# Start-up pipeline of the first group's tiles: a second buffer for the full-precision q/k rows, and a new interleaving of tile 0 and tile 1 with the last batch's scaling and quantising on ScalarE and VectorE

A Trainium2 kernel in raw Bass, reviewed for correctness before it was run.

## The reference

~~~python
import numpy as np
import jax
import jax.numpy as jnp
def _softmax(x, axis=-1):
    return jax.nn.softmax(x, axis=axis)
def _gelu(x):
    return jax.nn.gelu(x, approximate=True)
def _silu(x):
    return jax.nn.silu(x)
def _sigmoid(x):
    return jax.nn.sigmoid(x)
def _layernorm(x, axis=-1, eps=1e-05):
    m = jnp.mean(x, axis=axis, keepdims=True)
    v = jnp.var(x, axis=axis, keepdims=True)
    return (x - m) / jnp.sqrt(v + eps)
def _scatter_add(tgt, idx, src, axis=0):
    return tgt.at[idx].add(src)
def _segment_sum(src, seg, n):
    return jax.ops.segment_sum(src, seg, n)
kernel_name = 'mk_xattn_ffn_d1_seqx_r4_aa7a8a'
def setup_inputs(seed: int=0):
    np.random.seed(seed)
    _w = jnp.asarray
    def _rec_inputs():
        import jax
        import jax.numpy as jnp
        _rk = jax.random.key(seed)
        x = -4.161e-06 + 1 * jax.random.normal(jax.random.fold_in(_rk, 1), (4, 512, 512), jnp.float32)
        _lenS = 512 - jax.random.randint(jax.random.fold_in(_rk, 7), (4,), 0, max(1, 512 // 4) + 1, jnp.int32)
        _lenS2 = 512 - jax.random.randint(jax.random.fold_in(_rk, 8), (4,), 0, max(1, 512 // 4) + 1, jnp.int32)
        _ctx_2048P = jax.random.normal(jax.random.fold_in(_rk, 11), (4, 16, 512), jnp.float32)
        _ctx_2048c = jax.random.dirichlet(jax.random.fold_in(_rk, 511), 0.3 * jnp.ones((16,), jnp.float32), (4, 512))
        _ctx_2048t = jnp.einsum('bsk,bkd->bsd', _ctx_2048c, _ctx_2048P)
        _ctx_2048t = _ctx_2048t * jax.lax.rsqrt(jnp.mean(jnp.square(_ctx_2048t)) + 1e-12) * 0.953939
        ctx_2048 = -0.000192764 + 0.999654 * (_ctx_2048t + 0.3 * jax.random.normal(jax.random.fold_in(_rk, 611), (4, 512, 512), jnp.float32))
        return (x, ctx_2048)
    x, ctx_2048 = _rec_inputs()
    def _L0_xattn_setup():
        import jax, jax.numpy as jnp
        import numpy as np
        FP8_MAX = 448.0
        EPS = 1e-05
        def _fp8_roundtrip(x):
            return x.astype(jnp.float8_e4m3fn).astype(jnp.float32)
        def _div_clamp_fp8(x, scale):
            y = jnp.clip(x.astype(jnp.float32) / scale, -FP8_MAX, FP8_MAX)
            y = y.astype(jnp.bfloat16).astype(jnp.float32)
            return _fp8_roundtrip(y)
        def _ln(x, w, b):
            mu = jnp.mean(x, axis=-1, keepdims=True)
            var = jnp.mean(jnp.square(x - mu), axis=-1, keepdims=True)
            return (x - mu) * jax.lax.rsqrt(var + EPS) * w + b
        def _fp8_linear_pertensor(x, wq, w_scale, in_scale):
            xq = _div_clamp_fp8(x, in_scale)
            return jnp.einsum('bsi,oi->bso', xq * in_scale, wq) * w_scale
        def _gqa(q, k, v):
            scale = 1.0 / np.sqrt(q.shape[-1])
            scores = jnp.einsum('bsghd,btgd->bghst', q, k) * scale
            p = jax.nn.softmax(scores, axis=-1)
            return jnp.einsum('bghst,btgd->bsghd', p, v)
        key = jax.random.key(seed)
        ks = jax.random.split(key, 8)
        B, S, SC, H, NH, G, D = (2, 512, 128, 512, 16, 8, 128)
        def qw(k, out_f, in_f):
            w = jax.random.normal(k, (out_f, in_f), jnp.float32) * 0.02
            sc = jnp.max(jnp.abs(w)) / FP8_MAX
            return (_fp8_roundtrip(w / sc), sc.astype(jnp.float32))
        wq, wq_s = qw(ks[0], NH * D, H)
        wqx, wqx_s = qw(ks[1], NH * D, H)
        wk, wk_s = qw(ks[2], G * D, H)
        wv, wv_s = qw(ks[3], G * D, H)
        wproj, wp_s = qw(ks[4], H, 2 * NH * D)
        return {'hidden_states': jax.random.normal(ks[5], (B, S, H), jnp.float32), 'cond': jax.random.normal(ks[6], (B, SC, H), jnp.float32), 'ln_w': jnp.ones((H,), jnp.float32), 'ln_b': jnp.zeros((H,), jnp.float32), 'wq': wq, 'wq_scale': wq_s, 'q_in_scale': jnp.full((H,), 0.05, jnp.float32), 'wqx': wqx, 'wqx_scale': wqx_s, 'qx_in_scale': jnp.full((H,), 0.05, jnp.float32), 'wk': wk, 'wk_scale': wk_s, 'k_in_scale': jnp.full((H,), 0.05, jnp.float32), 'wv': wv, 'wv_scale': wv_s, 'v_in_scale': jnp.full((H,), 0.05, jnp.float32), 'w_kv_x': jax.random.normal(ks[7], (2 * G * D, H), jnp.float32) * 0.02, 'qln_w': jnp.ones((D,), jnp.float32), 'qln_b': jnp.zeros((D,), jnp.float32), 'kln_w': jnp.ones((D,), jnp.float32), 'kln_b': jnp.zeros((D,), jnp.float32), 'qxln_w': jnp.ones((D,), jnp.float32), 'qxln_b': jnp.zeros((D,), jnp.float32), 'kxln_w': jnp.ones((D,), jnp.float32), 'kxln_b': jnp.zeros((D,), jnp.float32), 'wproj': wproj, 'proj_w_scale': wp_s, 'proj_in_scale': jnp.asarray(0.05, jnp.float32), 'proj_smooth': jnp.full((2 * NH * D,), 0.05, jnp.float32)}
    _L0_xattn_all = _L0_xattn_setup()
    _L0_xattn_in = {k: v for k, v in _L0_xattn_all.items() if k in ('ln_w', 'ln_b', 'wq', 'wq_scale', 'q_in_scale', 'wqx', 'wqx_scale', 'qx_in_scale', 'wk', 'wk_scale', 'k_in_scale', 'wv', 'wv_scale', 'v_in_scale', 'w_kv_x', 'qln_w', 'qln_b', 'kln_w', 'kln_b', 'qxln_w', 'qxln_b', 'kxln_w', 'kxln_b', 'wproj', 'proj_w_scale', 'proj_in_scale', 'proj_smooth')}
    del _L0_xattn_all
    def _L0_ffn_setup():
        import jax, jax.numpy as jnp
        import numpy as np
        DIM = 512
        HID = 1408
        ZERO_POINT = 128.0
        def _qlinear(x, wq, scale):
            W = (wq.astype(jnp.float32) - ZERO_POINT) * scale[:, None]
            return jnp.einsum('bsd,hd->bsh', x, W)
        key = jax.random.key(seed)
        ks = jax.random.split(key, 7)
        B, S = (4, 512)
        sg = jax.random.uniform(ks[1], (HID,)) * (0.02 / np.sqrt(DIM)) + 0.0001
        su = jax.random.uniform(ks[3], (HID,)) * (0.02 / np.sqrt(DIM)) + 0.0001
        sd = jax.random.uniform(ks[5], (DIM,)) * (0.02 / np.sqrt(HID)) + 0.0001
        return {'x': jax.random.normal(ks[0], (B, S, DIM), dtype=jnp.float32), 'wq_gate': jax.random.randint(ks[2], (HID, DIM), 0, 64, dtype=jnp.int32), 's_gate': sg, 'wq_up': jax.random.randint(ks[4], (HID, DIM), 0, 64, dtype=jnp.int32), 's_up': su, 'wq_down': jax.random.randint(ks[6], (DIM, HID), 0, 64, dtype=jnp.int32), 's_down': sd}
    _L0_ffn_all = _L0_ffn_setup()
    _L0_ffn_in = {k: v for k, v in _L0_ffn_all.items() if k in ('wq_gate', 's_gate', 'wq_up', 's_up', 'wq_down', 's_down')}
    del _L0_ffn_all
    return {'x': x, 'ctx_2048': ctx_2048, 'L0_xattn_ln_w': _L0_xattn_in['ln_w'], 'L0_xattn_ln_b': _L0_xattn_in['ln_b'], 'L0_xattn_wq': _L0_xattn_in['wq'], 'L0_xattn_wq_scale': _L0_xattn_in['wq_scale'], 'L0_xattn_q_in_scale': _L0_xattn_in['q_in_scale'], 'L0_xattn_wqx': _L0_xattn_in['wqx'], 'L0_xattn_wqx_scale': _L0_xattn_in['wqx_scale'], 'L0_xattn_qx_in_scale': _L0_xattn_in['qx_in_scale'], 'L0_xattn_wk': _L0_xattn_in['wk'], 'L0_xattn_wk_scale': _L0_xattn_in['wk_scale'], 'L0_xattn_k_in_scale': _L0_xattn_in['k_in_scale'], 'L0_xattn_wv': _L0_xattn_in['wv'], 'L0_xattn_wv_scale': _L0_xattn_in['wv_scale'], 'L0_xattn_v_in_scale': _L0_xattn_in['v_in_scale'], 'L0_xattn_w_kv_x': _L0_xattn_in['w_kv_x'], 'L0_xattn_qln_w': _L0_xattn_in['qln_w'], 'L0_xattn_qln_b': _L0_xattn_in['qln_b'], 'L0_xattn_kln_w': _L0_xattn_in['kln_w'], 'L0_xattn_kln_b': _L0_xattn_in['kln_b'], 'L0_xattn_qxln_w': _L0_xattn_in['qxln_w'], 'L0_xattn_qxln_b': _L0_xattn_in['qxln_b'], 'L0_xattn_kxln_w': _L0_xattn_in['kxln_w'], 'L0_xattn_kxln_b': _L0_xattn_in['kxln_b'], 'L0_xattn_wproj': _L0_xattn_in['wproj'], 'L0_xattn_proj_w_scale': _L0_xattn_in['proj_w_scale'], 'L0_xattn_proj_in_scale': _L0_xattn_in['proj_in_scale'], 'L0_xattn_proj_smooth': _L0_xattn_in['proj_smooth'], 'L0_ffn_wq_gate': _L0_ffn_in['wq_gate'], 'L0_ffn_s_gate': _L0_ffn_in['s_gate'], 'L0_ffn_wq_up': _L0_ffn_in['wq_up'], 'L0_ffn_s_up': _L0_ffn_in['s_up'], 'L0_ffn_wq_down': _L0_ffn_in['wq_down'], 'L0_ffn_s_down': _L0_ffn_in['s_down']}
def reference(x, ctx_2048, L0_xattn_ln_w, L0_xattn_ln_b, L0_xattn_wq, L0_xattn_wq_scale, L0_xattn_q_in_scale, L0_xattn_wqx, L0_xattn_wqx_scale, L0_xattn_qx_in_scale, L0_xattn_wk, L0_xattn_wk_scale, L0_xattn_k_in_scale, L0_xattn_wv, L0_xattn_wv_scale, L0_xattn_v_in_scale, L0_xattn_w_kv_x, L0_xattn_qln_w, L0_xattn_qln_b, L0_xattn_kln_w, L0_xattn_kln_b, L0_xattn_qxln_w, L0_xattn_qxln_b, L0_xattn_kxln_w, L0_xattn_kxln_b, L0_xattn_wproj, L0_xattn_proj_w_scale, L0_xattn_proj_in_scale, L0_xattn_proj_smooth, L0_ffn_wq_gate, L0_ffn_s_gate, L0_ffn_wq_up, L0_ffn_s_up, L0_ffn_wq_down, L0_ffn_s_down):
    import jax
    import jax.numpy as jnp
    def _L0_xattn_ref(hidden_states, cond, ln_w, ln_b, wq, wq_scale, q_in_scale, wqx, wqx_scale, qx_in_scale, wk, wk_scale, k_in_scale, wv, wv_scale, v_in_scale, w_kv_x, qln_w, qln_b, kln_w, kln_b, qxln_w, qxln_b, kxln_w, kxln_b, wproj, proj_w_scale, proj_in_scale, proj_smooth):
        import jax, jax.numpy as jnp
        import numpy as np
        FP8_MAX = 448.0
        EPS = 1e-05
        def _fp8_roundtrip(x):
            return x.astype(jnp.float8_e4m3fn).astype(jnp.float32)
        def _div_clamp_fp8(x, scale):
            y = jnp.clip(x.astype(jnp.float32) / scale, -FP8_MAX, FP8_MAX)
            y = y.astype(jnp.bfloat16).astype(jnp.float32)
            return _fp8_roundtrip(y)
        def _ln(x, w, b):
            mu = jnp.mean(x, axis=-1, keepdims=True)
            var = jnp.mean(jnp.square(x - mu), axis=-1, keepdims=True)
            return (x - mu) * jax.lax.rsqrt(var + EPS) * w + b
        def _fp8_linear_pertensor(x, wq, w_scale, in_scale):
            xq = _div_clamp_fp8(x, in_scale)
            return jnp.einsum('bsi,oi->bso', xq * in_scale, wq) * w_scale
        def _gqa(q, k, v):
            scale = 1.0 / np.sqrt(q.shape[-1])
            scores = jnp.einsum('bsghd,btgd->bghst', q, k) * scale
            p = jax.nn.softmax(scores, axis=-1)
            return jnp.einsum('bghst,btgd->bsghd', p, v)
        b, s, _ = hidden_states.shape
        sc = cond.shape[1]
        d = qln_w.shape[0]
        nh = wq.shape[0] // d
        g = wk.shape[0] // d
        hpg = nh // g
        ln_out = _ln(hidden_states, ln_w, ln_b)
        q = _fp8_linear_pertensor(ln_out, wq, wq_scale, q_in_scale).reshape(b, s, g, hpg, d)
        q = _ln(q, qln_w, qln_b)
        k = _fp8_linear_pertensor(ln_out, wk, wk_scale, k_in_scale).reshape(b, s, g, d)
        k = _ln(k, kln_w, kln_b)
        v = _fp8_linear_pertensor(ln_out, wv, wv_scale, v_in_scale).reshape(b, s, g, d)
        core = _gqa(q, k, v).reshape(b, s, nh * d)
        qx = _fp8_linear_pertensor(ln_out, wqx, wqx_scale, qx_in_scale).reshape(b, s, g, hpg, d)
        qx = _ln(qx, qxln_w, qxln_b)
        kvx = jnp.einsum('bsi,oi->bso', cond, w_kv_x)
        kx, vx = jnp.split(kvx, 2, axis=-1)
        kx = _ln(kx.reshape(b, sc, g, d), kxln_w, kxln_b)
        vx = vx.reshape(b, sc, g, d)
        xout = _gqa(qx, kx, vx).reshape(b, s, nh * d)
        cat = jnp.concatenate([core, xout], axis=-1)
        catq = _div_clamp_fp8(cat, proj_smooth)
        return jnp.einsum('bsi,oi->bso', catq, wproj) * (proj_in_scale * proj_w_scale)
    def _L0_ffn_ref(x, wq_gate, s_gate, wq_up, s_up, wq_down, s_down):
        import jax, jax.numpy as jnp
        import numpy as np
        DIM = 512
        HID = 1408
        ZERO_POINT = 128.0
        def _qlinear(x, wq, scale):
            W = (wq.astype(jnp.float32) - ZERO_POINT) * scale[:, None]
            return jnp.einsum('bsd,hd->bsh', x, W)
        gate = _qlinear(x, wq_gate, s_gate)
        gate = jax.nn.silu(gate)
        up = _qlinear(x, wq_up, s_up)
        return _qlinear(gate * up, wq_down, s_down)
    x = x + _L0_xattn_ref(_layernorm(x, axis=-1), ctx_2048, L0_xattn_ln_w, L0_xattn_ln_b, L0_xattn_wq, L0_xattn_wq_scale, L0_xattn_q_in_scale, L0_xattn_wqx, L0_xattn_wqx_scale, L0_xattn_qx_in_scale, L0_xattn_wk, L0_xattn_wk_scale, L0_xattn_k_in_scale, L0_xattn_wv, L0_xattn_wv_scale, L0_xattn_v_in_scale, L0_xattn_w_kv_x, L0_xattn_qln_w, L0_xattn_qln_b, L0_xattn_kln_w, L0_xattn_kln_b, L0_xattn_qxln_w, L0_xattn_qxln_b, L0_xattn_kxln_w, L0_xattn_kxln_b, L0_xattn_wproj, L0_xattn_proj_w_scale, L0_xattn_proj_in_scale, L0_xattn_proj_smooth)
    x = x + _L0_ffn_ref(_layernorm(x, axis=-1), L0_ffn_wq_gate, L0_ffn_s_gate, L0_ffn_wq_up, L0_ffn_s_up, L0_ffn_wq_down, L0_ffn_s_down)
    return x
_drawn_inputs = setup_inputs
def setup_inputs(seed=0):
    import zlib
    import numpy as np
    out = dict(_drawn_inputs(seed))
    spreads = {'L0_xattn_ln_w': (1.0, 0.6),
     'L0_xattn_ln_b': (0.0, 0.1),
     'L0_xattn_q_in_scale': (0.05000000074505806, 0.6),
     'L0_xattn_qx_in_scale': (0.05000000074505806, 0.6),
     'L0_xattn_k_in_scale': (0.05000000074505806, 0.6),
     'L0_xattn_v_in_scale': (0.05000000074505806, 0.6),
     'L0_xattn_qln_w': (1.0, 0.6),
     'L0_xattn_qln_b': (0.0, 0.8),
     'L0_xattn_kln_w': (1.0, 0.6),
     'L0_xattn_kln_b': (0.0, 0.8),
     'L0_xattn_qxln_w': (1.0, 0.6),
     'L0_xattn_qxln_b': (0.0, 0.692),
     'L0_xattn_kxln_w': (1.0, 0.6),
     'L0_xattn_kxln_b': (0.0, 0.8),
     'L0_xattn_proj_smooth': (0.05000000074505806, 0.2)}
    factors = {'L0_ffn_s_up': 2.936, 'L0_ffn_s_down': 3.076}
    for name, (base, spread) in spreads.items():
        noise = np.random.default_rng([zlib.crc32(name.encode()), seed]).standard_normal(out[name].shape)
        drawn = base * np.exp(spread * noise) if base else spread * noise
        out[name] = jnp.asarray(drawn.astype(out[name].dtype))
    for name, factor in factors.items():
        out[name] = (out[name] * factor).astype(out[name].dtype)
    return out
~~~

## The kernel before

This version passed the check below.

Parts that the change does not touch are left out, as marked.

~~~python
from contextlib import ExitStack
import numpy as np
import concourse.bass as bass
from concourse import mybir
F32 = mybir.dt.float32
BF16 = mybir.dt.bfloat16
I16 = mybir.dt.int16
I32 = mybir.dt.int32
ALU = mybir.AluOpType
ACT = mybir.ActivationFunctionType
AX_X = mybir.AxisListType.X
P = 128
B, T, DM = 4, 512, 512
NTOK = B * T
G, D = 8, 128
HPG = 2
NH = G * HPG
CH = DM // P
TT = T // P
HID = 1408
HC = HID // P
SETS = 4
GW = 8 * D
STAGE_SIZE = 4 * DM
HEADS = 2 * HPG
UNITS = HEADS * TT
TILES = 2 * TT
EPS = 1e-5
FP8_MAX = 448.0
EXPONENT = 0x7F80
MIN_BINADE = 2.0 ** -6
KEEP4 = 24.0
FREE = 1
W_FREE = 2
Y_FREE = 2
QUANT_STEPS = 4
QUANT_FREE = 2 * QUANT_STEPS
Z_FREE = 2 * 2
COLS = {}
# ... lines 40 to 43 left out
NCOLS = sum(n for _, n in COLS.values())
def block_kernel(nc, x, ctx_t, w_group, w_proj, w_gate, w_up, w_down, cols, s_down, out):
# ... lines 46 to 49 left out
    heads_dram = nc.dram_tensor("quantised_heads", (B, G, P, HEADS * T), BF16, kind="Internal").ap()
    stack = ExitStack()
    with stack:
        def sb(name, shape, dt):
            return stack.enter_context(nc.sbuf_tensor(name, shape, dt))
        def psum(name):
            return stack.enter_context(nc.psum_tensor(name, [P, 512], F32))
        def sem(name):
            return stack.enter_context(nc.semaphore(name))
# ... lines 59 to 83 left out
        class Carve:
            def __init__(self, region):
                self.region, self.at = region, 0
            def __call__(self, shape, dt):
                n = int(np.prod(shape)) * (2 if dt in (F32, I32) else 1)
                v = self.region[:, self.at:self.at + n]
                self.at += n
                if dt != BF16:
                    v = v.bitcast(dt)
                if len(shape) == 1:
                    return v
                names = "abcde"[:len(shape)]
                return v.rearrange(f"p ({' '.join(names)}) -> p {' '.join(names)}",
                                   **{k: s for k, s in zip(names[1:], shape[1:])})
        def c_(name, i=0, n=1):
            at = COLS[name][0] + i
            return col[:, at:at + n]
        carve = Carve(wide)
        xq = carve([SETS, CH, NTOK], BF16)
        ctx_hi = carve([CH, NTOK], BF16)
        ctx_lo = carve([CH, NTOK], BF16)
        PART, PAR = CH * GW, 2 * CH * GW
# ... lines 106 to 119 left out
        x_in = carve([2, TT, DM], F32)
        z1 = carve([TT, DM], F32)
        z2 = carve([TT, DM], F32)
        y4 = carve([2, SETS * T], BF16)
        mag4 = carve([2, SETS * T], BF16)
        sum4 = carve([2, SETS * T], BF16)
        ctx_raw = carve([NTOK], F32)
        rscale = mag4[:, 0, 0:2 * SETS * CH].bitcast(F32)
        carve = Carve(local)
        qk_hi = carve([2, 2, 3, T], BF16)
        qk_lo = carve([2, 2, 3, T], BF16)
        v_hi = carve([2, 2, TT, D], BF16)
        v_lo = carve([2, 2, TT, D], BF16)
        pt_hi = carve([2, TT, T], BF16)
        pt_lo = carve([2, TT, T], BF16)
        heads = carve([HEADS, T], BF16)
        y = carve([2, T], BF16)
        mag = carve([T], BF16)
        summed = carve([T], BF16)
        p_exp = carve([2, T], F32)
        p_norm = carve([2, T], F32)
        sq = carve([3 * D], F32)
        qn = carve([2, 3 * D], F32)
        qk_full = carve([3 * D], F32)
        carve = Carve(local)
        x1 = carve([2 * TT * DM], F32)
        z3 = carve([TT, DM], F32)
        y_out = carve([2, DM], F32)
        sdown = carve([DM], F32)
        h_hi = carve([HC, T], BF16)
        h_lo = carve([HC, T], BF16)
        zt_hi = carve([CH, T], BF16)
        zt_lo = carve([CH, T], BF16)
        ps_s = [psum(f"ps_s{i}") for i in range(2)]
        ps_pt = [psum(f"ps_pt{i}") for i in range(2)]
        ps_pj = [psum(f"ps_pj{i}") for i in range(2)]
        ps_qt = psum("ps_qt")
        ps_o = psum("ps_o")
        ps_up = [ps_qt, ps_o]
        EARLY_BANKS = [*ps_pj, ps_qt]
        START_BANKS = [*ps_pj, *ps_s]
        def raw(c):
            return w_raw[:, bass.ds((c % 2) * GW, GW)]
        waited_act = sem("waited_act")
        waited_dve = sem("waited_dve")
        cols_in = sem("cols_in")
        ident_zero = sem("ident_zero")
        ones_set = sem("ones_set")
        const_ready = sem("const_ready")
# ... lines 169 to 176 left out
        ln_z = sem("ln_z")
        zt_done = sem("zt_done")
        y4_done = sem("y4_done")
        quant_step = sem("quant_step")
# ... lines 181 to 196 left out
        qt_done = sem("qt_done")
        full_done = sem("full_done")
        qklo_done = sem("qklo_done")
        s_done = sem("s_done")
        max_done = sem("max_done")
# ... lines 202 to 232 left out
        LN_STEPS = 2 * TT
        EARLY_ROW = G * HEADS - PAR // DM
        EARLY_PIECES = (G * HEADS - EARLY_ROW) // (GW // DM)
        ROWS = STAGE_SIZE // DM
        PROJ_PIECES = EARLY_ROW // ROWS
        N_STAGE = PROJ_PIECES + 2 * CH + -(-HC // ROWS)
        SLOTS = B * UNITS
        GROUP_TILES = B * TILES
        GROUP_HEADS = B * HEADS
        MAX_LAG, EXP_LAG, SUM_LAG, NORM_LAG = 1, 1, 2, 2
        TURN_LAG, HI_LAG, LO_LAG = 3, 4, 4
        PV_LAG, Y_LAG, QUANT_LAG, STORE_LAG = 6, 9, 10, 11
        SQ_LAG, VAR_LAG, QN_LAG = 1, 1, 2
        QT_LAG, QK_LAG, REST_LAG = 5, 6, 6
        PREP_FIRST, PREP_STEP = 4, 10
        SUMS_LAG, CENTRE_LAG, SCALE_LAG, W_HI_LAG, W_LO_LAG = 2, 2, 3, 4, 5
        TAIL = 4 + STORE_LAG
        EARLY_SLOTS = [2 + 5 * n for n in range(EARLY_PIECES)]
        CONVERT_LAG = 3
        STAGE_SLOTS = [SLOTS - UNITS + 2 + 2 * n for n in range(PROJ_PIECES)]
        STAGE_SLOTS += [SLOTS + CONVERT_LAG + n for n in range(TAIL - CONVERT_LAG - 3)]
        CONVERT_SLOTS = [slot + CONVERT_LAG for slot in STAGE_SLOTS]
        HEADS_SLOT = STORE_LAG + SLOTS - UNITS
        EARLY_TILES, EARLY_FIRST = 3, SLOTS + 3
        EARLY_STEP = -(-EARLY_TILES * G * HEADS // (SLOTS + TAIL - EARLY_FIRST))
        def slots(last):
            return range(SLOTS + (TAIL if last else 0))
        def unit_at(slot, lag, first):
            u = slot - lag
            return [u] if u < SLOTS and (u >= 0 or not first) else []
        def head_at(slot, lag, first):
            u = slot - lag - (TT - 1)
            return [u // TT] if u % TT == 0 and u < SLOTS and (u >= 0 or not first) else []
        def tile_at(slot, lag, first, last):
            k, odd = divmod(slot - lag - 1, 2)
            n = GROUP_TILES - TILES if last else GROUP_TILES
            return [k] if not odd and k < n and (k >= 0 or not first) else []
        def prep_at(slot, lag, last):
            return [c for c in range(CH) if PREP_FIRST + PREP_STEP * c + lag == slot and not last]
        def tile_place(k):
            return (k // TILES + 1) % 2, k % TILES
        START_LAG = 2
        def at_start(t):
            return isinstance(t, int) and t < TILES
        def tile_bank(i, t):
            return START_BANKS[i % len(START_BANKS)] if at_start(t) else ps_pj[i % 2]
        def stage_pieces(wp_d, wg_d, wu_d, wd_d):
            pieces = []
            v = wp_d.rearrange("(f p) n -> p f n", p=P)
            for r in range(0, EARLY_ROW, ROWS):
                pieces.append((v[:, r:r + ROWS], wp[:, r:r + ROWS], 0.0))
            for k, src in enumerate((wg_d, wu_d)):
                v = src.rearrange("(c p) n -> p c n", p=P)
                for c in range(CH):
                    pieces.append((v[:, c:c + 1], wgu[:, c:c + 1, k * HID:(k + 1) * HID], -128.0))
            v = wd_d.rearrange("(c p) n -> p c n", p=P)
            for r in range(0, HC, ROWS):
                rows = slice(r, min(r + ROWS, HC))
                pieces.append((v[:, rows], wd[:, rows], -128.0))
            return pieces
        def early_piece(n):
            r = EARLY_ROW + n * (GW // DM)
            rows = slice(r, r + GW // DM)
            return w_proj.rearrange("(f p) n -> p f n", p=P)[:, rows], wp[:, rows]
        block = stack.enter_context(nc.Block())
        @block.sync
        def _(sp):
            for first in (x_loaded, w_loaded, heads_stored, *out_stored):
                sp.sem_inc(first, 16 * FREE)
# ... lines 302 to 330 left out
            def group(g, first, last):
                for slot in slots(last):
# ... lines 333 to 356 left out
                    if last and slot == HEADS_SLOT:
# ... lines 358 to 360 left out
                        sp.dma_start(x_res[:], x_tiles[0]).then_inc(x_back, 16)
            group(0, True, False)
            with sp.Fori(1, G - 1) as g:
                group(g, False, False)
            group(G - 1, False, True)
            for n in range(len(STAGE_SLOTS), N_STAGE):
                stage_load(n)
            sp.wait_ge(heads_done, B * HEADS * G)
            sp.dma_start(sdown[:], s_down).then_inc(sdown_in, 16)
            def store(b, tt):
                sp.wait_ge(out_ready, TT * b + tt + 1)
                dst = out_tiles[b, tt] if isinstance(b, int) else out_tiles[bass.ds(b, 1), tt].rearrange("o p d -> (o p) d")
                sp.dma_start(dst, y_out[:, tt % 2]).then_inc(out_stored[tt % 2], 16)
            sp.wait_ge(heads_stored, 16 * (B * G + FREE))
# ... lines 375 to 387 left out
        def _(pe):
            mm, tr = nc.tensor.matmul, nc.tensor.transpose
            pe.wait_ge(const_ready, 1)
            with pe.Fori(0, B) as b:
                pe.wait_ge(ln_z, 2 * b + 2 + Z_FREE)
                for c in range(CH):
                    pe.wait_ge(y4_done, CH * b + c - 1 + Y_FREE)
                    for tt in range(TT):
                        last = tr(ps_pt[c % 2][:, tt * P:(tt + 1) * P], z2[:, tt, c * P:(c + 1) * P], ident[:])
                    last.then_inc(zt_done, 1)
            def w_at(par, part, c, at, n):
                start = part * PART + c * GW + at
# ... lines 400 to 430 left out
            def turn_qk(i, t):
                pe.wait_ge(qn_done, t + 1)
                pe.wait_ge(full_done, t)
                for h in range(3):
                    last = tr(ps_qt[:, h * D:(h + 1) * D], qn[:, i % 2, h * D:(h + 1) * D], ident[:])
# ... lines 436 to 450 left out
            def group(g, first, last):
                for slot in slots(last):
# ... lines 453 to 474 left out
                    if last and slot >= EARLY_FIRST:
                        if slot == EARLY_FIRST:
                            pe.wait_ge(early_done, EARLY_PIECES)
                            pe.wait_ge(stage_done, PROJ_PIECES)
                            pe.wait_ge(heads_back, 16)
                            pe.wait_ge(full_done, GROUP_TILES * G)
                            pe.wait_ge(qn_done, GROUP_TILES * G)
                        at = EARLY_STEP * (slot - EARLY_FIRST)
                        for n in range(at, min(at + EARLY_STEP, EARLY_TILES * G * HEADS)):
                            out_matmul(EARLY_BANKS[n // (G * HEADS)], n // (G * HEADS), n % (G * HEADS))
                    for u in unit_at(slot, 0, first):
                        b, head, qt = u // UNITS, u // TT % HEADS, u % TT
                        cross, hh = head // HPG, head % HPG
                        if u % (UNITS // 2) == 0:
                            pe.wait_ge(qklo_done, TILES * (B * g + b) + TT * (1 + cross))
                        if not first or u >= 2:
                            pe.wait_ge(exp_done, SLOTS * g + u - 1)
# ... lines 492 to 495 left out
                        mm(ps_s[u % 2][:], q_h, k_l, start=False, stop=False)
                        mm(ps_s[u % 2][:], q_l, k_h, start=False, stop=True).then_inc(s_done, 1)
                    for u in unit_at(slot, TURN_LAG, first):
                        pe.wait_ge(norm_done, SLOTS * g + u + 1)
                        if not first or u >= 2:
                            pe.wait_ge(ptlo_done, SLOTS * g + u - 1)
                        for tc in range(TT):
                            last_tr = tr(ps_pt[u % 2][:, tc * P:(tc + 1) * P], p_norm[:, u % 2, tc * P:(tc + 1) * P],
                                         ident[:])
                        last_tr.then_inc(pt_done, 1)
            group(0, True, False)
            with pe.Fori(1, G - 1) as g:
                group(g, False, False)
            group(G - 1, False, True)
            def out_projection(b):
                pe.wait_ge(heads_back, 16 * (b + 1))
# ... lines 512 to 535 left out
            def down(b, overlapped):
                pe.wait_ge(hlo_done, HC * (b + 1))
                for tt in range(TT):
                    if tt >= 2:
                        pe.wait_ge(scaled_done, TT * b + tt - 1)
                    elif overlapped:
                        pe.wait_ge(x1_done, TT * (b + 1) + tt + 3)
                    for m in range(HC):
                        ts = slice(tt * P, (tt + 1) * P)
                        mm(ps_s[tt % 2][:], h_hi[:, m, ts], wd[:, m], start=(m == 0), stop=False)
                        last = mm(ps_s[tt % 2][:], h_lo[:, m, ts], wd[:, m], start=False, stop=(m == HC - 1))
                    last.then_inc(down_done, 1)
            for tt in range(EARLY_TILES, TT):
# ... lines 549 to 553 left out
            with pe.Fori(1, B) as b:
                out_projection(b)
                down(b - 1, True)
                turn_z(b)
                gate_up(b)
            down(B - 1, False)
        @block.scalar
        def _(act):
# ... lines 562 to 569 left out
            def scale_chunk(b, c):
                act.wait_ge(zt_done, CH * b + c + 1)
                act.wait_ge(quant_step, QUANT_STEPS * (CH * b + c - 1) + QUANT_FREE)
                act.sem_inc(waited_act, 1)
                for s in range(SETS):
                    k = s * CH + c
                    last = a(y4[:, c % 2, s * T:(s + 1) * T], ps_pt[c % 2][:], ACT.Identity,
                             scale=ln_scale[:, k:k + 1], bias=ln_bias[:, k:k + 1])
                last.then_inc(y4_done, 1)
            def ctx_part(b):
                act.wait_ge(ctx_loaded, 16 * (b + 1))
                act.sem_inc(waited_act, 1)
                a(ctx_hi[:, bass.ds(b, 1)].rearrange("p o t -> p (o t)"), ctx_raw[:], ACT.Copy).then_inc(ctx_hi_done, 1)
            with act.Fori(0, B - 1) as b:
                scale_chunk(b, 0)
                weight_hi(0, b, b + 1)
                scale_chunk(b, 1)
                ctx_part(b)
                scale_chunk(b, 2)
                scale_chunk(b, 3)
            def squares(i, t):
                act.wait_ge(proj_done, t + 1)
                act.wait_ge(red_done, t)
                a(sq[:], tile_bank(i, t)[:, 0:3 * D], ACT.Square).then_inc(sq_done, 1)
            def v_part(b, i, t):
                a(v_hi[:, b % 2, i // TT, i % TT], tile_bank(i, t)[:, 3 * D:4 * D], ACT.Copy).then_inc(vhi_done, 1)
            def qk_part(b, i, t):
                act.wait_ge(qt_done, t + 1)
                act.wait_ge(qklo_done, t)
                cross, ts = i // TT, slice((i % TT) * P, (i % TT + 1) * P)
                w, bias = qscaled[:, 2 * cross:2 * cross + 1], qscaled[:, 2 * cross + 1:2 * cross + 2]
                kw, kb = ("kxln_w", "kxln_b") if cross else ("kln_w", "kln_b")
                q_in, k_in = ps_qt[:, 0:2 * D], ps_qt[:, 2 * D:3 * D]
                a(qk_hi[:, b % 2, cross, 0:2, ts], q_in.rearrange("p (h t) -> p h t", h=2), ACT.Identity, bias=bias, scale=w)
                a(qk_hi[:, b % 2, cross, 2, ts], k_in, ACT.Identity, bias=c_(kb), scale=c_(kw))
                a(qk_full[:, 0:2 * D], q_in, ACT.Identity, bias=bias, scale=w)
                a(qk_full[:, 2 * D:3 * D], k_in, ACT.Identity, bias=c_(kb), scale=c_(kw)).then_inc(full_done, 1)
            scale_chunk(B - 1, 0)
            weight_hi(0, B - 1, B)
            scale_chunk(B - 1, 1)
            ctx_part(B - 1)
            scale_chunk(B - 1, 2)
            scale_chunk(B - 1, 3)
            for i in range(TILES):
                squares(i, i)
                v_part(0, i, i)
                if i >= START_LAG:
                    qk_part(0, i - START_LAG, i - START_LAG)
            for i in range(TILES - START_LAG, TILES):
                qk_part(0, i, i)
            act.wait_ge(xq_odd, B * CH // 2 + FREE)
            act.wait_ge(xq_even, B * CH // 2)
            def convert(n):
                src, dst, offset = stage_pieces(w_proj, w_gate, w_up, w_down)[n]
                act.wait_ge(stage_loaded[n % 2], 16 * (n // 2 + 1))
                rows, width = src.shape[1], src.shape[2]
                raw = stage[:, n % 2, 0:rows * width].bitcast(src.dtype).rearrange("p (r w) -> p r w", w=width)
                a(dst, raw, ACT.Copy, bias=offset).then_inc(stage_done, 1)
            def group(g, first, last):
                for slot in slots(last):
                    for k in tile_at(slot, SQ_LAG, first, last):
                        b, i = tile_place(k)
                        t = GROUP_TILES * g + TILES + k
                        squares(i, t)
                        v_part(b, i, t)
                    for u in unit_at(slot, HI_LAG, first):
                        H, qt = u // TT, u % TT
                        act.wait_ge(pt_done, SLOTS * g + u + 1)
                        if qt == 0 and (not first or H >= 2):
                            act.wait_ge(pv_done, GROUP_HEADS * g + H - 1)
                        a(pt_hi[:, H % 2, :, qt * P:(qt + 1) * P], ps_pt[u % 2].rearrange("p (c t) -> p c t", c=TT),
                          ACT.Copy).then_inc(pthi_done, 1)
                    for k in tile_at(slot, QK_LAG, first, last):
                        qk_part(*tile_place(k), GROUP_TILES * g + TILES + k)
                    for H in head_at(slot, Y_LAG, first):
                        act.wait_ge(pv_done, GROUP_HEADS * g + H + 1)
                        if not first or H >= 2:
                            act.wait_ge(heads_done, GROUP_HEADS * g + H - 1)
                        act.sem_inc(waited_act, 1)
                        column = HEADS * (g + H // GROUP_HEADS) + H % HEADS
                        a(y[:, H % 2], ps_o[:], ACT.Copy, scale=rsmooth[:, bass.ds(column, 1)]).then_inc(y_done, 1)
                    for c in prep_at(slot, W_HI_LAG, last):
                        weight_hi((g + 1) % 2, c, CH * g + CH + c + 1)
                    for u in unit_at(slot, EXP_LAG, first):
                        act.wait_ge(max_done, SLOTS * g + u + 1)
                        if not first or u >= 2:
                            act.wait_ge(norm_done, SLOTS * g + u - 1)
                        a(p_exp[:, u % 2], ps_s[u % 2][:], ACT.Exp, bias=neg_max[:, u % 4:u % 4 + 1],
                          accum_out=p_sum[:, u % 4:u % 4 + 1]).then_inc(exp_done, 1)
                    if last and slot - CONVERT_LAG in EARLY_SLOTS:
# ... lines 660 to 663 left out
                    if last and slot in CONVERT_SLOTS:
                        convert(CONVERT_SLOTS.index(slot))
            group(0, True, False)
            with act.Fori(1, G - 1) as g:
                group(g, False, False)
            group(G - 1, False, True)
            for n in range(len(CONVERT_SLOTS), N_STAGE):
                convert(n)
            def finish(b):
# ... lines 673 to 679 left out
                for m in range(HC):
                    act.wait_ge(gate_done, HC * b + m + 1)
                    if m >= 2:
                        act.wait_ge(hid_done, HC * b + m - 1)
                    a(silu[:, m % 2], ps_pj[m % 2][:], ACT.Silu, scale=c_("s_gate", m)).then_inc(silu_done, 1)
                    if m >= 1:
                        h_part(m - 1)
# ... lines 687 to 690 left out
        def _(pool):
# ... lines 692 to 695 left out
            nc.gpsimd.memset(minus_half[:], -0.5).then_inc(const_ready, 1)
            tt_ = nc.gpsimd.tensor_tensor
            def spread_cols(v):
                return v.unsqueeze(2).to_broadcast([P, 8, D])
            def by_head(c):
                return raw(c).rearrange("p (k d) -> p k d", k=8)
            def weight_centre(c, count):
                pool.wait_ge(w_step, 2 * count)
                tt_(by_head(c), by_head(c), spread_cols(w_mean[:]), ALU.subtract).then_inc(w_centred, 1)
            def weight_scale(c, count):
                pool.wait_ge(w_centred, count)
                tt_(by_head(c), by_head(c), spread_cols(wscale[:, bass.ds(8 * c, 8)]), ALU.mult).then_inc(w_scaled, 1)
            def power(n):
                pool.wait_ge(ln_var, n + 1)
                tt_(rstd[:], spread[:], minus_half[:, 0:TT], ALU.pow).then_inc(ln_rstd, 1)
            pool.wait_ge(const_ready, 2)
            pool.wait_ge(scales_ready, 1)
            def odd_chunk(b, c):
                pool.wait_ge(quant_step, QUANT_STEPS * (CH * b + c + 1) + QUANT_FREE)
                tt_(xq[:, :, c, bass.ds(b * T, T)], sum4[:, 1].rearrange("p (s t) -> p s t", t=T),
                    mag4[:, 1].rearrange("p (s t) -> p s t", t=T), ALU.subtract).then_inc(xq_odd, 1)
            pool.sem_inc(xq_odd, FREE)
# ... lines 718 to 720 left out
            def rests(b):
                pool.wait_ge(w_hi_done, b + 1)
                tt_(w_bf[:, bass.ds(b * GW + PART, GW)], raw(b), w_bf[:, bass.ds(b * GW, GW)], ALU.subtract)\
                    .then_inc(w_ready, 1)
                pool.wait_ge(ctx_hi_done, b + 1)
                tt_(ctx_lo[:, bass.ds(b, 1)].rearrange("p o t -> p (o t)"), ctx_raw[:],
                    ctx_hi[:, bass.ds(b, 1)].rearrange("p o t -> p (o t)"), ALU.subtract).then_inc(ctx_lo_done, 1)
            power(0)
            power(1)
            prepare_weights(0)
            with pool.Fori(0, B - 1) as b:
                power(2 * b + 2)
                rests(b)
                odd_chunk(b, 1)
                power(2 * b + 3)
                prepare_weights(b + 1)
                odd_chunk(b, 3)
            rests(B - 1)
            def head_power(i, t):
                pool.wait_ge(var_done, t + 1)
                tt_(head_rstd[:, i % 2, 0:3], head_var[:, i % 2, 0:3], minus_half[:, 0:3], ALU.pow).then_inc(rstd_done, 1)
            def qk_rest(b, i, t):
                pool.wait_ge(full_done, t + 1)
                cross, ts = i // TT, slice((i % TT) * P, (i % TT + 1) * P)
                tt_(qk_lo[:, b % 2, cross, :, ts], qk_full[:].rearrange("p (h t) -> p h t", h=3),
                    qk_hi[:, b % 2, cross, :, ts], ALU.subtract).then_inc(qklo_done, 1)
            for i in range(TILES):
                head_power(i, i)
                if i >= START_LAG:
                    qk_rest(0, i - START_LAG, i - START_LAG)
            for i in range(TILES - START_LAG, TILES):
                qk_rest(0, i, i)
            def group(g, first, last):
                for slot in slots(last):
                    for c in prep_at(slot, CENTRE_LAG, last):
                        weight_centre(c, CH * g + CH + c + 1)
                    for c in prep_at(slot, SCALE_LAG, last):
                        weight_scale(c, CH * g + CH + c + 1)
                    for k in tile_at(slot, VAR_LAG, first, last):
                        head_power(tile_place(k)[1], GROUP_TILES * g + TILES + k)
                    for u in unit_at(slot, NORM_LAG, first):
                        pool.wait_ge(rsum_done, SLOTS * g + u + 1)
                        if not first or u >= 2:
                            pool.wait_ge(pt_done, SLOTS * g + u - 1)
                        tt_(p_norm[:, u % 2], p_exp[:, u % 2], r_sum[:, u % 4:u % 4 + 1].to_broadcast([P, T]), ALU.mult)\
                            .then_inc(norm_done, 1)
                    for k in tile_at(slot, REST_LAG, first, last):
                        qk_rest(*tile_place(k), GROUP_TILES * g + TILES + k)
            group(0, True, False)
            with pool.Fori(1, G - 1) as g:
                group(g, False, False)
            group(G - 1, False, True)
            with pool.Fori(0, B) as b:
                power(2 * B + b)
                for m in range(HC):
                    pool.wait_ge(hhi_done, HC * b + m + 1)
                    tt_(h_lo[:, m], hid[:, m % 2], h_hi[:, m], ALU.subtract).then_inc(hlo_done, 1)
        @block.vector
        def _(dve):
# ... lines 780 to 786 left out
            dve.wait_ge(cols_in, 16)
            v.reciprocal(rscale, c_("in_scale", 0, SETS * CH)).then_inc(ones_set, 1)
            v.reciprocal(rsmooth[:], c_("smooth", 0, NH * 2))
            v.tensor_tensor(pscale[:], c_("proj_in"), c_("proj_w"), ALU.mult)
            for k, name in enumerate(("qln_w", "qln_b", "qxln_w", "qxln_b")):
                v.tensor_scalar(qscaled[:, k:k + 1], c_(name), float(D) ** -0.5, None, ALU.mult)
            v.memset(centre[:, 3:4], 0.0)
            v.memset(centre[:, 7:8], 0.0)
            v.memset(wscale[:], 1.0).then_inc(ones_set, 1)
            dve.wait_ge(ones_set, 3)
            for s in range(SETS):
                sets = slice(s * CH, (s + 1) * CH)
                v.tensor_tensor(ln_scale[:, sets], c_("ln_w", 0, CH), rscale[:, sets], ALU.mult)
                v.tensor_tensor(ln_bias[:, sets], c_("ln_b", 0, CH), rscale[:, sets], ALU.mult)
            for k, s in ((0, 0), (1, 0), (2, 2), (3, 3), (4, 1), (5, 1)):
                last = v.tensor_scalar(wscale[:].rearrange("p (c k) -> p c k", k=8)[:, :, k], c_("in_scale", s * CH, CH),
                                       c_("w_scale", s), None, ALU.mult)
            last.then_inc(scales_ready, 1)
            dve.wait_ge(scales_ready, 1)
# ... lines 806 to 847 left out
            def x_at(b):
                xb = local[:, bass.ds((b % 2) * (2 * TT * DM), 2 * TT * DM)].bitcast(F32)
                return lambda tt: xb[:, tt * DM:(tt + 1) * DM]
            def z1_at(tt):
                return z1[:, tt]
            def quantise_chunk(b, c, own=False):
                n = CH * b + c
                dve.wait_ge(y4_done, n + 1 + Y_FREE)
# ... lines 856 to 859 left out
                if own or c % 2 == 0:
                    dve.wait_ge(quant_step, QUANT_STEPS * (n + 1) + QUANT_FREE)
                    v.tensor_tensor(xq[:, :, c, bass.ds(b * T, T)], sum4[:, c % 2].rearrange("p (s t) -> p s t", t=T),
                                    mag4[:, c % 2].rearrange("p (s t) -> p s t", t=T), ALU.subtract)\
                        .then_inc(xq_odd if c % 2 else xq_even, 1)
            dve.wait_ge(x_loaded, 16 * (1 + FREE))
            layer_norm(0, x_at(0), z1)
# ... lines 867 to 869 left out
            with dve.Fori(0, B - 1) as b:
# ... lines 871 to 873 left out
                ln_stats(x_at(b + 1))
                quantise_chunk(b, 0)
                ln_variance(n)
                quantise_chunk(b, 1)
                ln_apply(n, x_at(b + 1), z1)
                dve.wait_ge(ln_z, n + 1 + Z_FREE)
                dve.sem_inc(waited_dve, 1)
                ln_stats(z1_at)
                quantise_chunk(b, 2)
                ln_variance(n + 1)
                dve.wait_ge(w_centred, b + 1)
                weight_sums(b + 1, b + 2)
                dve.wait_ge(zt_done, CH * (b + 1))
                ln_apply(n + 1, z1_at, z2)
                quantise_chunk(b, 3)
            def head_variance(i, t):
                dve.wait_ge(sq_done, t + 1)
                v.tensor_reduce(sq_sum[:, i % 2, 0:3], sq[:].rearrange("p (h d) -> p h d", h=3), AX_X, ALU.add)\
                    .then_inc(red_done, 1)
                dve.wait_ge(red_done, t + 1)
                v.tensor_scalar(head_var[:, i % 2, 0:3], sq_sum[:, i % 2, 0:3], 1.0 / D, EPS, ALU.mult, ALU.add)\
                    .then_inc(var_done, 1)
            def v_rest(b, i, t):
                dve.wait_ge(vhi_done, t + 1)
                v.tensor_tensor(v_lo[:, b % 2, i // TT, i % TT], tile_bank(i, t)[:, 3 * D:4 * D],
                                v_hi[:, b % 2, i // TT, i % TT], ALU.subtract).then_inc(vlo_done, 1)
            def head_norm(i, t):
                dve.wait_ge(rstd_done, t + 1)
                if not isinstance(t, int) or t >= 2:
                    dve.wait_ge(qt_done, t - 1)
                v.tensor_tensor(qn[:, i % 2].rearrange("p (h d) -> p h d", h=3),
                                tile_bank(i, t)[:, 0:3 * D].rearrange("p (h d) -> p h d", h=3),
                                head_rstd[:, i % 2, 0:3].unsqueeze(2).to_broadcast([P, 3, D]), ALU.mult)\
                    .then_inc(qn_done, 1)
            for c in range(CH - 1):
                quantise_chunk(B - 1, c, True)
            head_variance(0, 0)
            v_rest(0, 0, 0)
            quantise_chunk(B - 1, CH - 1, True)
            for i in range(1, TILES):
                head_variance(i, i)
                v_rest(0, i, i)
                head_norm(i - 1, i - 1)
            head_norm(TILES - 1, TILES - 1)
            def group(g, first, last):
                for slot in slots(last):
                    for c in prep_at(slot, SUMS_LAG, last):
                        weight_sums(c, CH * g + CH + c + 1)
                    for u in unit_at(slot, MAX_LAG, first):
                        dve.wait_ge(s_done, SLOTS * g + u + 1)
                        v.tensor_reduce(neg_max[:, u % 4:u % 4 + 1], ps_s[u % 2][:], AX_X, ALU.max, negate=True)\
                            .then_inc(max_done, 1)
                    for H in head_at(slot, QUANT_LAG, first):
                        head = H % HEADS
                        dve.wait_ge(y_done, GROUP_HEADS * g + H + 1 + FREE)
                        def stored():
                            if head == 0:
                                dve.wait_ge(heads_stored, 16 * (B * g + H // HEADS + FREE))
                        n = B * CH + GROUP_HEADS * g + H
                        quantise(n, y[:, H % 2], mag, summed)
                        dve.wait_ge(quant_step, QUANT_STEPS * (n + 1) + QUANT_FREE)
                        stored()
                        v.tensor_tensor(heads[:, head], summed, mag, ALU.subtract).then_inc(heads_done, 1)
                    for u in unit_at(slot, SUM_LAG, first):
                        dve.wait_ge(exp_done, SLOTS * g + u + 1)
                        v.reciprocal(r_sum[:, u % 4:u % 4 + 1], p_sum[:, u % 4:u % 4 + 1]).then_inc(rsum_done, 1)
                    for c in prep_at(slot, W_LO_LAG, last):
                        weight_lo((g + 1) % 2, c, CH * g + CH + c + 1)
                    for k in tile_at(slot, QN_LAG, first, last):
                        head_norm(tile_place(k)[1], GROUP_TILES * g + TILES + k)
                    for k in tile_at(slot, VAR_LAG, first, last):
                        head_variance(tile_place(k)[1], GROUP_TILES * g + TILES + k)
                    for u in unit_at(slot, LO_LAG, first):
                        H, qt = u // TT, u % TT
# ... lines 948 to 951 left out
                    for k in tile_at(slot, VAR_LAG, first, last):
                        v_rest(*tile_place(k), GROUP_TILES * g + TILES + k)
            group(0, True, False)
            with dve.Fori(1, G - 1) as g:
                group(g, False, False)
            group(G - 1, False, True)
            def x1_at(b, tt):
                if isinstance(b, int):
                    at = (b % 2) * TT * DM + tt * DM
                    return x1[:, at:at + DM]
                return x1[:, bass.ds((b % 2) * (TT * DM) + tt * DM, DM)]
            def residual(b, banks):
                dve.wait_ge(x_back, 16 * (b + 1))
# ... lines 965 to 979 left out
            def hidden(b):
# ... lines 981 to 985 left out
                for m in range(HC):
                    dve.wait_ge(silu_done, HC * b + m + 1)
                    dve.wait_ge(up_done, HC * b + m + 1)
                    if m >= 2:
                        dve.wait_ge(hlo_done, HC * b + m - 1)
                    v.scalar_tensor_tensor(hid[:, m % 2], ps_up[m % 2][:], c_("s_up", m), silu[:, m % 2],
                                           ALU.mult, ALU.mult).then_inc(hid_done, 1)
            residual(0, [*EARLY_BANKS, ps_s[EARLY_TILES % 2]])
# ... lines 994 to 999 left out
def kernel(**inputs):
# ... lines 1001 to 1005 left out
    def per_group(w, n):
        return w.reshape(G, n, DM).transpose(0, 2, 1)
    kvx = xa["w_kv_x"]
    w_group = np.concatenate([per_group(xa["wq"], 256), per_group(xa["wk"], 128), per_group(xa["wv"], 128),
# ... lines 1010 to 1038 left out
    args = [nc.dram_tensor(n, v.shape, mybir.dt.from_np(v.dtype), kind="ExternalInput").ap() for n, v in arrays.items()]
    out = nc.dram_tensor("out", (NTOK, DM), F32, kind="ExternalOutput").ap()
# ... lines 1041 to 1044 left out
~~~

## The change

The eight tiles projected before the group loop used to share one `qk_full` buffer, so ScalarE could not write tile t until GpSimd had subtracted tile t-1. The change alternates `qk_full` with a still unused part of `p_norm` and relaxes the wait by one tile. It also moves tile 0's squares and v copy ahead of the last `scale_chunk`, and spreads the last two quantised chunks of the last batch between the first tiles on VectorE. The aim is a shorter serial chain before the attention loop, with the same arithmetic.

~~~diff
--- before.py
+++ after.py
@@ -140,8 +140,9 @@
         p_norm = carve([2, T], F32)
         sq = carve([3 * D], F32)
         qn = carve([2, 3 * D], F32)
         qk_full = carve([3 * D], F32)
+        start_full = [qk_full, p_norm[:, 0, 0:3 * D]]
         carve = Carve(local)
         x1 = carve([2 * TT * DM], F32)
         z3 = carve([TT, DM], F32)
         y_out = carve([2, DM], F32)
@@ -273,8 +274,10 @@
             return (k // TILES + 1) % 2, k % TILES
         START_LAG = 2
         def at_start(t):
             return isinstance(t, int) and t < TILES
+        def full_of(i, t):
+            return start_full[i % 2] if at_start(t) else qk_full
         def tile_bank(i, t):
             return START_BANKS[i % len(START_BANKS)] if at_start(t) else ps_pj[i % 2]
         def stage_pieces(wp_d, wg_d, wu_d, wd_d):
             pieces = []
@@ -594,26 +597,34 @@
             def v_part(b, i, t):
                 a(v_hi[:, b % 2, i // TT, i % TT], tile_bank(i, t)[:, 3 * D:4 * D], ACT.Copy).then_inc(vhi_done, 1)
             def qk_part(b, i, t):
                 act.wait_ge(qt_done, t + 1)
-                act.wait_ge(qklo_done, t)
+                if not at_start(t):
+                    act.wait_ge(qklo_done, t)
+                elif t >= 2:
+                    act.wait_ge(qklo_done, t - 1)
+                full = full_of(i, t)
                 cross, ts = i // TT, slice((i % TT) * P, (i % TT + 1) * P)
                 w, bias = qscaled[:, 2 * cross:2 * cross + 1], qscaled[:, 2 * cross + 1:2 * cross + 2]
                 kw, kb = ("kxln_w", "kxln_b") if cross else ("kln_w", "kln_b")
                 q_in, k_in = ps_qt[:, 0:2 * D], ps_qt[:, 2 * D:3 * D]
                 a(qk_hi[:, b % 2, cross, 0:2, ts], q_in.rearrange("p (h t) -> p h t", h=2), ACT.Identity, bias=bias, scale=w)
                 a(qk_hi[:, b % 2, cross, 2, ts], k_in, ACT.Identity, bias=c_(kb), scale=c_(kw))
-                a(qk_full[:, 0:2 * D], q_in, ACT.Identity, bias=bias, scale=w)
-                a(qk_full[:, 2 * D:3 * D], k_in, ACT.Identity, bias=c_(kb), scale=c_(kw)).then_inc(full_done, 1)
+                a(full[:, 0:2 * D], q_in, ACT.Identity, bias=bias, scale=w)
+                a(full[:, 2 * D:3 * D], k_in, ACT.Identity, bias=c_(kb), scale=c_(kw)).then_inc(full_done, 1)
             scale_chunk(B - 1, 0)
             weight_hi(0, B - 1, B)
             scale_chunk(B - 1, 1)
             ctx_part(B - 1)
             scale_chunk(B - 1, 2)
+            act.wait_ge(zt_done, B * CH)
+            squares(0, 0)
+            v_part(0, 0, 0)
             scale_chunk(B - 1, 3)
             for i in range(TILES):
-                squares(i, i)
-                v_part(0, i, i)
+                if i >= 1:
+                    squares(i, i)
+                    v_part(0, i, i)
                 if i >= START_LAG:
                     qk_part(0, i - START_LAG, i - START_LAG)
             for i in range(TILES - START_LAG, TILES):
                 qk_part(0, i, i)
@@ -741,9 +752,9 @@
                 tt_(head_rstd[:, i % 2, 0:3], head_var[:, i % 2, 0:3], minus_half[:, 0:3], ALU.pow).then_inc(rstd_done, 1)
             def qk_rest(b, i, t):
                 pool.wait_ge(full_done, t + 1)
                 cross, ts = i // TT, slice((i % TT) * P, (i % TT + 1) * P)
-                tt_(qk_lo[:, b % 2, cross, :, ts], qk_full[:].rearrange("p (h t) -> p h t", h=3),
+                tt_(qk_lo[:, b % 2, cross, :, ts], full_of(i, t).rearrange("p (h t) -> p h t", h=3),
                     qk_hi[:, b % 2, cross, :, ts], ALU.subtract).then_inc(qklo_done, 1)
             for i in range(TILES):
                 head_power(i, i)
                 if i >= START_LAG:
@@ -904,17 +915,17 @@
                 v.tensor_tensor(qn[:, i % 2].rearrange("p (h d) -> p h d", h=3),
                                 tile_bank(i, t)[:, 0:3 * D].rearrange("p (h d) -> p h d", h=3),
                                 head_rstd[:, i % 2, 0:3].unsqueeze(2).to_broadcast([P, 3, D]), ALU.mult)\
                     .then_inc(qn_done, 1)
-            for c in range(CH - 1):
-                quantise_chunk(B - 1, c, True)
-            head_variance(0, 0)
-            v_rest(0, 0, 0)
-            quantise_chunk(B - 1, CH - 1, True)
-            for i in range(1, TILES):
+            quantise_chunk(B - 1, 0, True)
+            quantise_chunk(B - 1, 1, True)
+            for i in range(TILES):
                 head_variance(i, i)
                 v_rest(0, i, i)
-                head_norm(i - 1, i - 1)
+                if i < 2:
+                    quantise_chunk(B - 1, 2 + i, True)
+                if i >= 1:
+                    head_norm(i - 1, i - 1)
             head_norm(TILES - 1, TILES - 1)
             def group(g, first, last):
                 for slot in slots(last):
                     for c in prep_at(slot, SUMS_LAG, last):
~~~

## The check

The check is the build for the chip, then a run in the instruction-level simulator with its race detector on. The run must end, and the outputs must be finite and agree with the reference within bounds. The ways it can end:

A. it passes
B. a data race: two accesses to the same memory (SBUF, PSUM or DRAM) that nothing orders, a PSUM bank conflict among them
C. a semaphore race: a wait that different increments can meet, or an increment or clear that is not ordered with a wait and can change what the wait sees
D. deadlock or hang: instructions wait on each other for ever, whether the build finds the cycle, the simulator stops, or the run times out
E. NaN or inf turns up in an output or on the way
F. wrong values: finite, but they differ from the reference by more than the check allows
G. a read of memory that was never written or still holds another tile's data, or an access out of bounds
H. the build refuses the kernel: no space, an operand or instruction that the hardware rules do not allow, or a check of the builder such as low-precision accumulation
I. the chip stops the program with an error

## The review, before the run

**Placement of the second buffer.** In units of two bytes within `local`, `p_exp` starts at 28672, `p_norm` at 30720 and `sq` at 32768. The opening layout is `x_in` 0–8191, `z1` to 12287, `z2` to 16383, `y4` to 20479, `mag4` to 24575, `sum4` to 28671 and `ctx_raw` to 32767. This assumes the left-out lines restart the carve on `local`, as `x_at` implies. In the opening phase only `ctx_raw` touches `p_norm[:, 0, 0:384]`, and its last readers, `ctx_part(B - 1)` and GpSimd's `rests(B - 1)`, are finished before tile 1's `qk_part` writes there.

**Reuse of the two full buffers.** Tile t writes buffer t%2 after `act.wait_ge(qklo_done, t - 1)`, so tile t-2's subtract is finished. Tiles 0 and 1 need no wait. Tile 8 is outside `at_start`, waits for `qklo_done` 8 and returns to `qk_full`. Inside `Fori`, t is not an int, so the old path remains. Writer and reader both choose through `full_of(i, t)` with the same arguments.

**`p_norm[0]` handed to the softmax.** ScalarE's tile 7 write reaches GpSimd through `full_done` 8. GpSimd reads it in `qk_rest(0, 7, 7)` and later writes `p_norm[:, 0]` for unit 0. No semaphore chain covers that read: PE's first score waits only for `qklo_done` 4, and `qk_part(7)` only for 6. GpSimd program order does, on the same partitions and so the same core. This is a write after a read on one engine; the kernel's self-waits that are shown guard reads of fresh results. This is the place the race detector is most likely to question.

**Early `v_part(0, 0, 0)`.** `v_hi` (12288–14335) and `v_lo` (14336–16383) lie over `z2`. PE's transposes read `z2` until `zt_done` 16, and the new `act.wait_ge(zt_done, B * CH)` precedes the write. `v_rest` inherits that order through `vhi_done`.

**Can that wait be met?** The last transpose waits for `y4_done` ≥ 12+3-1+2 = 16, which is 14 real increments, so chunk 13 must be scaled. `scale_chunk(B - 1, 1)` comes earlier on ScalarE.

**Cycle through the new order.**
- `scale_chunk(B - 1, 2)` needs `quant_step` 60, less 8 initial = 52, which is chunks 0–12.
- `scale_chunk(B - 1, 3)` needs 64, which is chunks 0–13. VectorE finishes both before `head_variance(0, 0)`.
- Chunk 14 needs only `scale_chunk(B - 1, 2)`, already issued before `squares(0, 0)`.
- Chunk 15 follows `head_variance(1, 1)`, whose squares come after `scale_chunk(B - 1, 3)`.
- `head_norm(0)` still follows `head_variance(1)`, and `qk_part(0)` still follows `squares(2)`.

Weights and context do not close a loop: `weight_hi(0, B - 1, B)` and `ctx_part(B - 1)` precede the early squares, and GpSimd's `rests(B - 1)` precedes `head_power(0, 0)`.

**Left-out PE wait on `xq`.** Tile 0 must not require batch 3's chunks 14 or 15, and tile 1 must not require chunk 15. Both tiles read batch 0 only. The old order already forbade waiting for chunk 15 before tile 0. A wait on all even chunks before tile 0 would now deadlock, but the data does not call for one.

**PSUM.** The start tiles use `ps_pj` and `ps_s`; `scale_chunk` reads `ps_pt[1]`. `v_rest` follows ScalarE's last read of its bank. `ps_qt` is still guarded by `full_done`, which the relaxed wait leaves alone.

**Quantiser buffers.** `y4`, `mag4` and `sum4` keep their chunk order. `pt_hi` over `y4` is still behind ScalarE's waits on `xq_odd` and `xq_even`.

**Counts and shapes.** Tile 0's squares are skipped in the loop, so `sq_done` and `vhi_done` still get eight start increments. All four chunks are quantised once. Both full buffers are [128, 384] F32 and rearrange to [128, 3, 128]. Numerics are untouched.

Least trusted: GpSimd's unit-0 write over `p_norm[0]` after `qk_rest(7)`, held by program order alone.

A 82%, B 8%, C 1%, D 5%, E 0.5%, F 1.5%, G 1%, H 0.5%, I 0.5%.
Forecast: A.

## The result

The version failed with a data race.

~~~text
RaceCondition: Single-core race (core 0)
WRITE(local) without proper synchronization with prior op READ(local) which is Pool instruction #54, but this WRITE is only synchronized with Pool instructions through #52.
Prior Instruction I-10372 :  PL TensorTensor wait:S[full_done]>=8 out=[dt.bfloat16@local_set+8064:[[35840, 128], [512, 3], [1, 128]]] in=[dt.float32@local_set+15360:[[17920, 128], [1, 384]], dt.bfloat16@local_set+1920:[[35840, 128], [512, 3], [1, 128]]] op=AluOpType.subtract  update:S[qklo_done]++1
Current Instruction I-10376 :  PL TensorTensor wait:S[rsum_done]>=1 out=[dt.float32@local_set+15360:[[17920, 128], [1, 512]]] in=[dt.float32@local_set+14336:[[17920, 128], [1, 512]], dt.float32@r_sum_set:[[4, 128], [0, 512]]] op=AluOpType.mult  update:S[norm_done]++1
Prior Instruction Traceback:
  File 
~~~

## The repair

A later version passed the same check. Against the failing version:

~~~diff
--- before.py
+++ after.py
@@ -755,18 +755,19 @@
                 cross, ts = i // TT, slice((i % TT) * P, (i % TT + 1) * P)
                 tt_(qk_lo[:, b % 2, cross, :, ts], full_of(i, t).rearrange("p (h t) -> p h t", h=3),
                     qk_hi[:, b % 2, cross, :, ts], ALU.subtract).then_inc(qklo_done, 1)
             for i in range(TILES):
                 head_power(i, i)
                 if i >= START_LAG:
                     qk_rest(0, i - START_LAG, i - START_LAG)
             for i in range(TILES - START_LAG, TILES):
                 qk_rest(0, i, i)
+            pool.wait_ge(qklo_done, TILES)
             def group(g, first, last):
                 for slot in slots(last):
                     for c in prep_at(slot, CENTRE_LAG, last):
                         weight_centre(c, CH * g + CH + c + 1)
                     for c in prep_at(slot, SCALE_LAG, last):
                         weight_scale(c, CH * g + CH + c + 1)
                     for k in tile_at(slot, VAR_LAG, first, last):
                         head_power(tile_place(k)[1], GROUP_TILES * g + TILES + k)
                     for u in unit_at(slot, NORM_LAG, first):
~~~

## Why

**The fault.** The change gives odd start tiles a second full-precision buffer: `start_full = [qk_full, p_norm[:, 0, 0:3 * D]]`, chosen by `full_of`. Thus `qk_rest` on GpSimd (Pool) reads `p_norm[:, 0]` for tiles 1, 3, 5 and 7. The first softmax unit then writes that memory, also on Pool: `tt_(p_norm[:, u % 2], ...)`, which for u = 0 waits only for `rsum_done` and carries no `pt_done` wait, because of `if not first or u >= 2`. No semaphore orders that write after tile 7's read.

**The message.** The prior instruction waits for `full_done` >= 8, which is t = 7 in `pool.wait_ge(full_done, t + 1)`. Its output offset agrees: `qk_lo` starts at 6144, cross = 1 adds 1536 and the last token slice adds 384, giving 8064. Its input at float32 offset 15360 is `p_norm`, which starts at 30720 in two-byte units. The current instruction waits for `rsum_done` >= 1, which is unit 0, and writes 512 float32 at the same offset.

**Where "through #52" comes from.** Unit 0's chain runs from PE's score to VectorE's maximum, ScalarE's exp, VectorE's reciprocal and `rsum_done`. Of the printed `qklo_done` waits that feed it, two matter, the last on each engine.
- PE waits for TILES * 0 + TT * 1 = 4 before unit 0.
- ScalarE, in `qk_part` for t = 7, waits for t - 1 = 6 before it reaches the exp.

The stronger one, 6, proves that tile 5's subtract is complete. In Pool's code the loop ends with `qk_rest` for tile 5, and tiles 6 and 7 follow directly. The printed waits are part of their instructions. Counting back from #54 as tile 7 then makes #53 tile 6 and #52 tile 5, which is the number in the message.

Pool reaches the write after tile 7's subtract in program order, with tile 8's `head_power` between them. The detector did not take that order as proof that the read had finished.

**What is not the cause.** The relaxed `act.wait_ge(qklo_done, t - 1)` only lowers the chain's knowledge. With the old `t`, ScalarE's last wait would be 7, and tile 7's read (count 8) would still be uncovered; this is not run. The moved `squares(0, 0)`, the `zt_done` wait and the reordered `quantise_chunk` calls stay in the repaired version, which passed.

**The repair.** The one added line, `pool.wait_ge(qklo_done, TILES)`, stands after the last `qk_rest` and before the group code. Each start `qk_rest` adds one to `qklo_done`, so 8 means that all eight have completed, tile 7's read included. Every later Pool write of `p_norm` follows it. The wait closes no cycle: all eight subtracts precede it on Pool, and ScalarE's `qk_part` for tile 7 needs only count 6. It is a true ordering by completion and no suppression of the check; the memory reuse itself is kept.

**Not settled.** The message shows that Pool order alone was refused in this case. It does not show what the detector does with same-engine order on the other engines.

## On a chip

Probably no harm, though no chip run is shown. The Trainium skill's page "GPSIMD Engine Reference" says that each core serves its own 16 partitions of every instruction and starts the next only after finishing its share, and both instructions here cover the same 128 partitions, so each core would read its part before overwriting it. That page does not discuss a write after a read as such, so this is an inference.

## The review in hindsight

The review named the place exactly and chose another letter. It wrote "No semaphore chain covers that read: PE's first score waits only for `qklo_done` 4, and `qk_part(7)` only for 6", which is the arithmetic behind the tool's "through #52", and it called this the place "the race detector is most likely to question".

The step that went wrong is "GpSimd program order does, on the same partitions and so the same core." That is an argument about the silicon, while the check includes a race detector. The review assumed without checking that the detector accepts Pool's program order for a write after a read, and gave B only 8%. It eased the doubt with "the kernel's self-waits that are shown guard reads of fresh results", which does not show that the other kind needs no wait.

Its own count decided the matter: 6 is less than the 8 that tile 7 needs, and no wait on Pool between the read and the write covered that read: `var_done` 9 and `rsum_done` 1 do not. The new loan of `p_norm` was also the reason unit 0's unguarded first write, safe before, now had an earlier reader that no wait covered.

The remaining findings, on deadlock, `z2` and the counts, agree with the repaired version passing.

## What to carry to other kernels

When a buffer is lent to an earlier phase, look at the first writes of its owner: waits skipped there with a condition such as `if not first or u >= 2` may have been right only because nobody used the memory before. Count which completion each semaphore chain proves, and compare it with the last borrowed use. In the run above the race detector did not accept GpSimd's program order for a write over its own earlier read, and the repair that passed waits on the reader's completion semaphore although the engine is the same.
